# Transformer tower: window attention, full attention with corner bias, gated FFN

A Trainium2 kernel in raw Bass, and a series of changes to it. Each change is traced through the code, then its result is given.

The stages run one after another, each with its own semaphores and on-chip tensors (`project_out` and `ffn` share `xnT` and `gate`), and each engine's program orders itself against the others only by counted waits. In `full_attention` 56 halves (8 phases of 7) each compute 100 scores on PE, which ACT turns into `prob` by `Exp`, Pool sums into `tile_sum` and PE weighs with `values` into `ps_o`. During one half PE also runs `fill` and DVE runs `take` for the next half: 714 entries per phase pass through the rotating banks of `ps_m`, giving row maxima and, by "turn" transposes, the shift rows that SP copies into `queries`. `s_ready` and `exp_done` guard the banks of `ps_s`, `m_ready` and `m_used` those of `ps_m`, and `q_in`, `k_in`, `v_in` and `shift_in` count DMA arrivals. DVE also copies `ps_o` into `out` and takes reciprocals of `den` in eight pieces, after which Pool normalizes and SP stores.

## The inputs

The reference program's inputs, by name, type and shape:

~~~text
x: float32 [4, 256, 56, 56]
L0_tok_w1: float32 [768, 256]
L0_tok_b1: float32 [768]
L0_tok_w2: float32 [256, 256]
L0_tok_b2: float32 [256]
L0_tok_pos_emb: float32 [7, 7]
L0_attn_qkv_w: float32 [256, 768]
L0_attn_qkv_b: float32 [768]
L0_attn_proj_w: float32 [256, 256]
L0_attn_proj_b: float32 [256]
L0_attn_rpb_table: float32 [127, 8]
L0_ffn_attention_mask: float32 [8, 1, 1, 4096]
L0_ffn_wr: float32 [256, 1]
L0_ffn_br: float32 [1]
L0_ffn_w1: float32 [256, 1024]
L0_ffn_b1: float32 [1024]
L0_ffn_w2: float32 [1024, 256]
L0_ffn_b2: float32 [256]
~~~

## The kernel

This version passes the check below. Parts that the changes do not touch are left out, as marked.

~~~python
from contextlib import ExitStack
import concourse.bass as bass
from concourse import mybir
ALU = mybir.AluOpType
ACT = mybir.ActivationFunctionType
AX = mybir.AxisListType
F32 = mybir.dt.float32
F32R = mybir.dt.float32r
B = 4
C = 256
CT = C // 128
SIDE = 56
N = SIDE * SIDE
NH = 8
DH = C // NH
WS = 4
GROUP = SIDE // 2 * WS
UNIT = 2 * GROUP
UNITS = B * N // UNIT
HALFROW = SIDE // 2
CH = 448
CHUNKS = B * N // CH
PER_IMAGE = N // CH
QT = 112
NQ = CH // QT
G = 2
HG = NH // G
FIRST = 64
KT = 1 + (N - FIRST) // 128
SLOTS = 5
STACK = 3 * DH
HID = 4 * C
HT = HID // 128
KEEP = max(1, N // 2) - 1
REL = 127
NEG = -1.0e30
EPS = 1e-5
def view(dram, offset, dims):
    return bass.AP(dram.tensor, offset, dims)
ONE = 1
def start_counts(nc, sems, more=None):
    with nc.Block() as block:
        @block.vector
        def _(dve):
            for s in sems:
                dve.sem_inc(s, ONE)
            for s, uses in (more or {}).items():
                dve.sem_inc(s, uses)
def setup_tables(nc, d):
    with ExitStack() as ctx:
        sb = lambda n, s, t=F32: ctx.enter_context(nc.sbuf_tensor(n, s, t))
        sem = lambda n: ctx.enter_context(nc.semaphore(n))
# ... lines 53 to 66 left out
        def _(sp):
# ... lines 68 to 82 left out
            for v in (1, 3):
                for off in (half * GROUP, half):
                    for part in (0, 28):
                        sp.dma_start(table(v, off + part * GROUP, [[GROUP, 28], [1, 28]]), d.negs).then_inc(masked, 16)
                        sp.dma_start(table(v, off + part * GROUP + 28, [[GROUP, 28], [1, 28]]),
                                     d.negs).then_inc(masked, 16)
# ... lines 89 to 98 left out
        def _(act):
            act.dma_start(rel[:, :], d.rpb).then_inc(rel_in, 16)
            act.wait_ge(edge_set, 1)
            act.dma_start(view(d.skew, 0, [[128 * 257, NH], [257, 128], [1, 255]]),
                          edge[:, :].unsqueeze(1).broadcast_to([NH, 128, 255])).then_inc(skewed, 16)
            act.wait_ge(skewed, 16)
            act.dma_start(corner[:, :, :], view(d.skew, 127, [[256, 128], [128 * 257, NH], [1, 128]])
                          ).then_inc(corner_in, 16)
            act.wait_ge(hi_set, 1)
            act.wait_ge(lo_set, 1)
            for g in range(G):
                act.dma_start(d.corner[g, :, 0], corner_hi[:, g * HG:(g + 1) * HG, :].bitcast(F32)).then_inc(corner_out, 16)
                act.dma_start(d.corner[g, :, 1], corner_lo[:, g * HG:(g + 1) * HG, :].bitcast(F32)).then_inc(corner_out, 16)
            act.wait_ge(corner_out, 16 * 2 * G)
        @block.vector
        def _(dve):
            nc.vector.memset(neg[:, :, :], NEG).then_inc(neg_set, 1)
            nc.vector.memset(edge[:, :], 0.0).then_inc(edge_zero, 1)
            dve.wait_ge(rel_in, 16)
            dve.wait_ge(edge_zero, 1)
            nc.vector.tensor_scalar(edge[:, 0:REL], rel[:, :], rel[:, REL - 1:REL], None,
                                    ALU.subtract).then_inc(edge_set, 1)
            dve.wait_ge(corner_in, 16)
            nc.vector.tensor_copy(corner_hi[:, :, :], corner[:, :, :]).then_inc(hi_set, 1)
            dve.wait_ge(hi_set, 1)
            nc.vector.tensor_tensor(corner_lo[:, :, :], corner[:, :, :], corner_hi[:, :, :].bitcast(F32),
                                    ALU.subtract).then_inc(lo_set, 1)
def window_attention(nc, d):
    with ExitStack() as ctx:
        sb = lambda n, s, t=F32: ctx.enter_context(nc.sbuf_tensor(n, s, t))
        ps = lambda n, s: ctx.enter_context(nc.psum_tensor(n, s, F32))
        sems = []
        def sem(name):
            sems.append(ctx.enter_context(nc.semaphore(name)))
            return sems[-1]
# ... lines 134 to 165 left out
        JOBS = 2 * CT + 2
        SCALE = 1.0 / float(DH) ** 0.5
        @block.sync
        def _(sp):
# ... lines 170 to 176 left out
            for u in range(2):
                sp.dma_start(xT[u][:, :, :], d.x[u]).then_inc(x_in[u], 16)
            def pair(m, last_row):
                sp.wait_ge(logit_ready, ONE + 4 * m)
                for half in range(2):
# ... lines 182 to 207 left out
        def _(pool):
            nc.gpsimd.memset(ident[:, :], 0.0).then_inc(id_zero, 1)
            pool.wait_ge(id_zero, ONE + 1)
            nc.gpsimd.affine_select(out=ident[:, :], in_=ident[:, :], compare_op=ALU.not_equal, fill=1.0, base=0,
                                    pattern=[[-1, 128]], channel_multiplier=1).then_inc(id_set, 1)
            nc.gpsimd.memset(ones[:, :], 1.0).then_inc(ones_set, 1)
            def shift(k, p):
                pool.wait_ge(top_ready, ONE + k + 1)
                nc.gpsimd.tensor_tensor(logit[p][:, :, :], logit[p][:, :, :],
                                        top[p][:, :].unsqueeze(2).broadcast_to([GROUP, NH, GROUP]),
                                        ALU.subtract).then_inc(shifted, 1)
            with pool.Fori(0, UNITS // 2) as m:
                for k in range(4):
                    shift(4 * m + k, k % 2)
        @block.tensor
        def _(pe):
# ... lines 224 to 237 left out
            def project_v(n, u, half):
# ... lines 239 to 243 left out
                mm.then_inc(qkv_ready, 1)
            def scores(n, u, half):
                k = 2 * n + half
                pe.wait_ge(logit_ready, ONE + k)
# ... lines 248 to 302 left out
        def _(dve):
            dve.wait_ge(consts_in, ONE + 16 * (3 + 2 * CT))
            def logits(n, u, half):
# ... lines 306 to 315 left out
                dve.wait_ge(logit_ready, ONE + k + 1)
                nc.vector.tensor_reduce(top[half][:, :], logit[half][:, :, :], AX.X, ALU.max).then_inc(top_ready, 1)
            def keep_v(n, u):
                for half in range(2):
# ... lines 320 to 393 left out
def project_qkv(nc, d):
    with ExitStack() as ctx:
        sb = lambda n, s, t=F32: ctx.enter_context(nc.sbuf_tensor(n, s, t))
        ps = lambda n, s: ctx.enter_context(nc.psum_tensor(n, s, F32))
        sems = []
        def sem(name):
            sems.append(ctx.enter_context(nc.semaphore(name)))
            return sems[-1]
# ... lines 402 to 437 left out
        QK = 2 * CT
        SCALE = float(DH) ** -0.5
        @block.sync
        def _(sp):
# ... lines 442 to 450 left out
            def stores(m):
                sp.wait_ge(h_kept, ONE + 2 * m + 2)
                sp.dma_start(d.h1[m], h1[:, :, :]).then_inc(h_out, 16)
                for job in range(QK):
                    sp.wait_ge(hi_ready, ONE + QK * m + job + 1)
                    sp.dma_start((d.q, d.k)[job // CT][job % CT, 0][:, bass.ds(m * CH, CH)], hi[job % 2][:, :].bitcast(F32)).then_inc(parts_out[job % 2], 16)
                    sp.wait_ge(lo_ready, ONE + QK * m + job + 1)
                    sp.dma_start((d.q, d.k)[job // CT][job % CT, 1][:, bass.ds(m * CH, CH)], lo[job % 2][:, :].bitcast(F32)).then_inc(parts_out[job % 2], 16)
                sp.wait_ge(v_kept, ONE + 2 * m + 2)
                sp.dma_start(d.v[m].rearrange("(i p) c -> p i c", p=QT), v[:, :, :]).then_inc(v_out, 16)
# ... lines 461 to 475 left out
        def _(pool):
            nc.gpsimd.memset(ident[:, :], 0.0).then_inc(id_zero, 1)
            pool.wait_ge(id_zero, ONE + 1)
            nc.gpsimd.affine_select(out=ident[:, :], in_=ident[:, :], compare_op=ALU.not_equal, fill=1.0, base=0,
                                    pattern=[[-1, 128]], channel_multiplier=1).then_inc(id_set, 1)
            nc.gpsimd.memset(minus_half[:, :], -0.5).then_inc(half_set, 1)
            pool.wait_ge(half_set, ONE + 1)
            def root(m):
                pool.wait_ge(veps_ready, ONE + m + 1)
                nc.gpsimd.tensor_tensor(rstd[:, :], veps[:, :], minus_half[:, :], ALU.pow).then_inc(rstd_ready, 1)
            def low(m, job):
                pool.wait_ge(hi_ready, ONE + QK * m + job + 1)
                pool.wait_ge(parts_out[job % 2], ONE + 32 * (QK // 2 * m + job // 2))
                nc.gpsimd.tensor_tensor(lo[job % 2][:, :], full[job % 2][:, :], hi[job % 2][:, :].bitcast(F32),
                                        ALU.subtract).then_inc(lo_ready, 1)
            root(0)
            with pool.Fori(0, CHUNKS - 1) as m:
                root(m + 1)
                for job in range(QK):
                    low(m, job)
            for job in range(QK):
                low(CHUNKS - 1, job)
# ... lines 498 to 597 left out
        def _(act):
            def keep_xT(m):
                act.wait_ge(v_ready, ONE + 2 * m)
                for c in range(CT):
                    act.wait_ge(xT_ready, ONE + CT * m + c + 1)
                    nc.scalar.activation(xnT[:, c, :], ps_x[:, c, 0:CH], ACT.Copy).then_inc(xT_kept, 1)
            def keep(m):
                for job in range(QK):
                    act.wait_ge(q_ready, ONE + QK * m + job + 1)
                    act.wait_ge(lo_ready, ONE + QK * m + job - job % 2)
                    nc.scalar.activation(full[job % 2][:, :], ps_q[:, job % 2, 0:CH], ACT.Identity,
                                         bias=bias_col[:, job:job + 1],
                                         scale=SCALE if job < CT else 1.0).then_inc(full_ready, 1)
            act.wait_ge(bias_set, ONE + 1)
            keep_xT(0)
            with act.Fori(0, CHUNKS - 1) as m:
                keep(m)
                keep_xT(m + 1)
            keep(CHUNKS - 1)
BLK = 128
AHEAD = 5 * BLK
PHASES = B * G
GROUP_BLOCKS = [range(-(-7 * s // 2), -(-7 * (s + 1) // 2)) for s in range(PER_IMAGE)]
TILE_BLOCK = [7 * s // 2 for s in range(PER_IMAGE)]
MAX_EACH = HG * PER_IMAGE
SPILLS = [10, 22, 10, 22, 10, 22, 16]
TURN_AFTER = 3
SUM_TILES = [(1, 2, 3, 4)] + [(t, t + 1, t + 2) for t in range(5, 23, 3)] + [(23, 24)]
def max_entries():
    entries, ends = [], []
    for s, blocks in enumerate(GROUP_BLOCKS):
        entries += [("max", s, blocks[0], j, c) for j in range(HG) for c in range(PER_IMAGE)]
        for p in range(2):
            entries += [("max", s, r, j, c) for r in blocks[1:] for j in (2 * p, 2 * p + 1) for c in range(PER_IMAGE)]
            entries.append(("turn", s, p))
    for e in [e for e in entries if e[0] == "turn"]:
        at = entries.index(e)
        entries.remove(e)
        entries.insert(min(len(entries), at + TURN_AFTER), e)
    maxes, need = 0, [MAX_EACH * (blocks[-1] + 1) + spill for blocks, spill in zip(GROUP_BLOCKS, SPILLS)]
    need[-1] -= SPILLS[-1]
    for n, e in enumerate(entries):
        maxes += e[0] == "max"
        if maxes == need[len(ends)] and (n + 1 == len(entries) or entries[n + 1][0] == "max"):
            ends.append(n + 1)
    begins = [SPILLS[-1]] + ends[:-1]
    slots = [[(e, 0) for e in range(a, z)] for a, z in zip(begins, ends)]
    slots[-1] += [(e, 1) for e in range(SPILLS[-1])]
    return entries, slots
def full_attention(nc, d):
    with ExitStack() as ctx:
        sb = lambda n, s, t=F32: ctx.enter_context(nc.sbuf_tensor(n, s, t))
        ps = lambda n, s: ctx.enter_context(nc.psum_tensor(n, s, F32))
        sems = []
        def sem(name):
            sems.append(ctx.enter_context(nc.semaphore(name)))
            return sems[-1]
        keys = [sb(f"keys{u}", [STACK + 1, HG, N], F32R) for u in range(2)]
        queries = [sb(f"queries{u}", [STACK + 1, HG, AHEAD], F32R) for u in range(2)]
        values = [sb(f"values{u}", [128, KT, HG * DH]) for u in range(2)]
        corner_hi = sb("corner_hi3", [128, HG, BLK], F32R)
        corner_lo = sb("corner_lo3", [128, HG, BLK], F32R)
        prob = sb("prob3", [128, SLOTS, HG, CH])
        tile_sum = [sb(f"tile_sum{i}", [128, HG, CH]) for i in range(2)]
        ident = sb("ident3", [128, 128])
        ident_r = sb("ident_r", [128, 128], F32R)
        ones = sb("ones3", [128, 2, DH])
        tops = sb("tops", [BLK, HG, 4, PER_IMAGE])
        shift = sb("shift", [BLK, 2, KT, 2])
        shift_rows = [sb(f"shift_rows{p}", [8, BLK], F32R) for p in range(2)]
        den = sb("den3", [128, CH])
        out = [sb(f"out{i}", [128, CH]) for i in range(2)]
        SB = 2
        MB = 4
        ps_s = ps("ps_s3", [128, SB, 512])
        ps_m = ps("ps_m", [128, MB, 512])
        ps_o = ps("ps_o", [128, 512])
        ps_d = ps("ps_d", [128, 512])
        s_ready, exp_done, tile_used, d_used, summed = (
            sem("s_ready3"), sem("exp_done"), sem("tile_used"), sem("d_used"), sem("summed"))
        m_ready, m_used, shift_ready = sem("m_ready"), sem("m_used"), sem("shift_ready")
        id_zero, id_set, idr_set, ones_set, rows_set, tops_set = (
            sem("id_zero3"), sem("id_set3"), sem("idr_set"), sem("ones_set3"), sem("rows_set"), sem("tops_set"))
        k_in = [[sem(f"k_in{u}_{j}") for j in range(HG)] for u in range(2)]
        v_in = [sem(f"v_in{u}") for u in range(2)]
        q_in = [[sem(f"q_in{v}_{pair}") for pair in range(2)] for v in range(2)]
        corner_in, ahead_in = sem("corner_in3"), sem("ahead_in")
        shift_in = [sem(f"shift_in{p}") for p in range(2)]
        o_kept, den_kept, recip_done, out_ready = sem("o_kept3"), sem("den_kept"), sem("recip_done"), sem("out_ready")
        out_out = [sem(f"out_out{u}") for u in range(2)]
        HALVES = PER_IMAGE * PHASES
        TILES = HG * KT
        SUMS = len(SUM_TILES)
        D_ITEMS = SUMS + 1
        BEHIND = SLOTS - 1
        RECIPS = 8
        NORMALIZE_AT = 21
        ROUND = G * PER_IMAGE
        entries, slots = max_entries()
        ENTRIES = len(entries)
        assert 2 * ENTRIES % MB == 0
        ADDS = [len(tiles) - 1 for tiles in SUM_TILES]
        ADDS_HALF = sum(ADDS)
        start_counts(nc, sems, {tile_used: BEHIND})
        block = ctx.enter_context(nc.Block())
        class Half:
            def __init__(self, n, k):
                q, r = divmod(k, ROUND)
                self.h = n * ROUND + k
                self.hm = r
                self.s = r % PER_IMAGE
                self.g = r // PER_IMAGE
                self.b = n + q
                self.p = n * G + (G * q + self.g)
                self.u = self.g
                self.v = r % 2
                self.has_before = not (n is FIRST_ROUND and k == 0)
                self.has_next = not (n is FIRST_ROUND and k == HALVES - 1)
        FIRST_ROUND = 0
        def halves(engine, half):
# ... lines 718 to 723 left out
        def after(x):
            n = Half(FIRST_ROUND, x.hm + 1)
            n.h = x.h + 1
            wraps = x.s == PER_IMAGE - 1
            n.p = x.p + int(wraps)
            n.b = x.b + int(wraps and x.g == 1)
            return n
        def last_phase(x):
            return isinstance(x.h, int) and x.h >= HALVES - PER_IMAGE
        def score_bank(hm, i):
            return (i + hm) % SB
        def bank_before(hm, i):
            if i >= SB:
                return i - SB + 1
            before = (hm - 1) % ROUND
            return max(k for k in range(TILES) if score_bank(before, k) == score_bank(hm, i)) + 1 - TILES
        def keys_of(t):
            return (0, FIRST) if t == 0 else (FIRST + 128 * (t - 1), 128)
        def entry_of_turn(s, p):
            return entries.index(("turn", s, p))
        def max_bank(u, e):
            return (e + u * ENTRIES) % MB
        def added(t):
            n = 0
            for tiles, adds in zip(SUM_TILES, ADDS):
                if t in tiles:
                    return n + max(1, tiles.index(t))
                n += adds
        @block.sync
        def _(sp):
            def load_keys(x, j):
                for row, part in ((0, 0), (DH, 1), (2 * DH, 0)):
                    sp.dma_start(keys[x.u][row:row + DH, j, :].bitcast(F32),
                                 d.k[x.g, part, j * DH:(j + 1) * DH, bass.ds(x.b * N, N)]).then_inc(k_in[x.u][j], 16)
            def load_values(x):
                cols = slice(x.g * HG * DH, (x.g + 1) * HG * DH)
                sp.dma_start(values[x.u][0:FIRST, 0, :], d.v_rows[x.b, 0:FIRST, cols]).then_inc(v_in[x.u], 16)
                sp.dma_start(values[x.u][:, 1:KT, :],
                             d.v_rows[x.b, FIRST:N, cols].rearrange("(t p) c -> p t c", p=128)).then_inc(v_in[x.u], 16)
            def load_queries(x):
                at = BLK * TILE_BLOCK[x.s]
                w = min(AHEAD, N - at)
                for pair in range(2):
                    rows = slice(2 * pair * DH, 2 * (pair + 1) * DH)
                    for row, part in ((0, 0), (DH, 0), (2 * DH, 1)):
                        sp.dma_start(queries[x.v][row:row + DH, 2 * pair:2 * pair + 2, 0:w].bitcast(F32),
                                     d.q[x.g, part, rows, bass.ds(x.b * N + at, w)].rearrange("(j d) n -> d j n", j=2)
                                     ).then_inc(q_in[x.v][pair], 16)
            def load_ahead(x):
                for row, part in ((0, 0), (DH, 0), (2 * DH, 1)):
                    sp.dma_start(queries[1 - x.v][row:row + DH, :, 4 * BLK:5 * BLK].bitcast(F32),
                                 d.q[x.g, part, :, bass.ds(x.b * N, BLK)].rearrange("(j d) n -> d j n", j=HG)
                                 ).then_inc(ahead_in, 16)
            def load_corner(x):
                sp.dma_start(corner_hi[:, :, :].bitcast(F32), d.corner[x.g, :, 0]).then_inc(corner_in, 16)
                sp.dma_start(corner_lo[:, :, :].bitcast(F32), d.corner[x.g, :, 1]).then_inc(corner_in, 16)
            def shifts(x, p):
                sp.wait_ge(m_used, ONE + ENTRIES * x.p + entry_of_turn(x.s, p) + 1)
                for j in range(2):
                    sp.dma_start(queries[x.v][STACK:STACK + 1, 2 * p + j, 0:4 * BLK].bitcast(F32),
                                 shift_rows[p][j:8:2, :].bitcast(F32)).then_inc(shift_in[p], 16)
            def store(x):
                sp.wait_ge(out_ready, ONE + x.h + 1)
                sp.dma_start(d.a2[G * PER_IMAGE * x.b + G * x.s + x.g], out[x.v][:, :]).then_inc(out_out[x.v], 16)
            def half(x):
                y = after(x)
                if x.has_next:
                    sp.wait_ge(s_ready, ONE + TILES * x.h)
                    load_queries(y)
                    if y.s == PER_IMAGE - 1 and not last_phase(y):
                        load_ahead(after(y))
                    more = not last_phase(x)
                    if more and x.s < HG:
                        load_keys(phase_after(x), x.s)
                    if more and x.s == 1:
                        load_corner(phase_after(x))
                    if more and x.s == HG:
                        load_values(phase_after(x))
                    shifts(y, 0)
                if x.has_before:
                    store(half_before(x))
                if x.has_next:
                    shifts(y, 1)
# ... lines 807 to 828 left out
        def _(pool):
# ... lines 830 to 840 left out
            def normalize(h, v):
                pool.wait_ge(recip_done, ONE + RECIPS * (h + 1))
                nc.gpsimd.tensor_tensor(out[v][:, :], out[v][:, :], den[:, :], ALU.mult).then_inc(out_ready, 1)
            def half(x):
                n = 0
                for k, tiles in enumerate(SUM_TILES):
                    if x.has_before or k > 1:
                        pool.wait_ge(d_used, ONE + x.h * D_ITEMS + (k if k > 1 else k - 1))
                    for before, t in zip(tiles, tiles[1:]):
                        pool.wait_ge(exp_done, ONE + x.h * TILES + HG * (t + 1))
                        left = prob[:, before % SLOTS, :, :]
                        if before != tiles[0]:
                            pool.wait_ge(summed, ONE + x.h * ADDS_HALF + n)
                            left = tile_sum[k % 2][:, :, :]
                        nc.gpsimd.tensor_tensor(tile_sum[k % 2][:, :, :], left, prob[:, t % SLOTS, :, :],
                                                ALU.add).then_inc(summed, 1)
                        n += 1
                        if t == NORMALIZE_AT and x.has_before:
                            normalize(x.h - 1, 1 - x.v)
# ... lines 860 to 868 left out
        def _(pe):
            pe.wait_ge(idr_set, ONE + 1)
            def score(x, t, j):
                at, k = keys_of(t)
                i = HG * t + j
                if t == 0 and j % 2 == 0:
                    pe.wait_ge(shift_in[j // 2], ONE + 32 * (x.h + 1))
                if x.has_before or i >= SB:
                    pe.wait_ge(exp_done, ONE + x.h * TILES + bank_before(x.hm, i))
                o = ps_s[0:k, score_bank(x.hm, i), :]
                last = t == KT - 1 and x.s == 0
                own = (CH * x.s) % BLK
                mm = nc.tensor.matmul(o[:, 0:CH], keys[x.u][:, j, at:at + k], queries[x.v][:, j, own:own + CH],
                                      start=True, stop=not last, skip_group_check=last)
                if last:
                    for part in (corner_hi, corner_lo):
                        mm = nc.tensor.matmul(o[:, 0:BLK], ident_r[:, :], part[:, j, :],
                                              start=False, stop=part is corner_lo, skip_group_check=True)
                mm.then_inc(s_ready, 1)
            def weigh(x, t):
                pe.wait_ge(exp_done, ONE + x.h * TILES + HG * (t + 1))
                if t == 0:
                    pe.wait_ge(o_kept, ONE + x.h)
                    if x.s == 0:
                        pe.wait_ge(v_in[x.u], ONE + 32 * (x.b + 1))
                for j in range(HG):
                    mm = nc.tensor.matmul(ps_o[j * DH:(j + 1) * DH, 0:CH], values[x.u][:, t, j * DH:(j + 1) * DH],
                                          prob[:, t % SLOTS, j, :], start=(t == 0), stop=(t == KT - 1))
                mm.then_inc(tile_used, 1)
            def total(x, k):
                if k == 0:
                    pe.wait_ge(den_kept, ONE + x.h)
                else:
                    pe.wait_ge(summed, ONE + x.h * ADDS_HALF + sum(ADDS[:k]))
                for j in range(HG):
                    moving = prob[:, 0, j, :] if k == 0 else tile_sum[(k - 1) % 2][:, j, :]
                    mm = nc.tensor.matmul(ps_d[j * DH:(j + 1) * DH, 0:CH], ones[:, int(k > 0), :], moving,
                                          start=(k == 0), stop=(k == SUMS))
                mm.then_inc(d_used, 1)
            def fill(y, e, next_phase):
                kind, group, *what = entries[e]
                p, u = y.p + next_phase, (y.u + next_phase) % 2
                if not (isinstance(p, int) and p == 0 and e < MB):
                    pe.wait_ge(m_used, ONE + ENTRIES * p + e - MB + 1)
                if kind == "turn":
                    pair, = what
                    pe.wait_ge(shift_ready, ONE + 2 * PER_IMAGE * p + 2 * group + pair + 1)
                    base = TILE_BLOCK[group]
                    nc.tensor.transpose(ps_m[0:8, max_bank(u, e), 0:BLK],
                                        shift[:, pair, base:base + 4, :].rearrange("q b j -> q (b j)"),
                                        ident[:, :]).then_inc(m_ready, 1)
                    return
                r, j, c = what
                v = (y.v + group + PER_IMAGE * next_phase - y.s) % 2
                very_first = isinstance(p, int) and p == 0 and group == 0
                ahead = r == GROUP_BLOCKS[group][0] and not very_first
                if group == 0 and r == 0 and c == 0:
                    pe.wait_ge(k_in[u][j], ONE + 48 * (y.b + int(next_phase and y.g == 1) + 1))
                    if j == 0 and not very_first:
                        pe.wait_ge(ahead_in, ONE + 48 * p)
                if j % 2 == 0 and c == 0 and r == (0 if very_first else GROUP_BLOCKS[group][1]):
                    pe.wait_ge(q_in[v][j // 2], ONE + 24 * (y.h - y.v) + 48)
                tile = queries[1 - v if ahead else v]
                at = 4 * BLK if ahead else BLK * (r - TILE_BLOCK[group])
                rows = min(BLK, N - BLK * r)
                corner = r == 0 and c == PER_IMAGE - 1
                if corner and j == 0:
                    pe.wait_ge(corner_in, ONE + 32 * (p + 1))
                o = ps_m[0:rows, max_bank(u, e), :]
                mm = nc.tensor.matmul(o[:, 0:CH], tile[0:STACK, j, at:at + rows], keys[u][0:STACK, j, c * CH:(c + 1) * CH],
                                      start=True, stop=not corner, skip_group_check=corner)
                if corner:
                    mm = nc.tensor.matmul(o[:, CH - BLK:CH], corner_hi[:, j, :], ident_r[:, :],
                                          start=False, stop=True, skip_group_check=True)
                mm.then_inc(m_ready, 1)
            bursts = {i: [] for i in range(TILES)}
            for t in range(0, KT, 2):
                i = HG * min(t + 2, KT) + 3
                bursts[i % TILES] += [(weigh, k, i >= TILES) for k in range(t, min(t + 2, KT))]
            bursts[HG * 4 + 3].append((total, 0, False))
            for k, tiles in enumerate(SUM_TILES):
                i = HG * tiles[-1] + 15
                while not bursts[i % TILES]:
                    i += 1
                bursts[i % TILES].append((total, k + 1, i >= TILES))
            for i in bursts:
                bursts[i].sort(key=lambda item: not item[2])
            def half(x):
                y = after(x)
                slot = [(e, n) for e, n in slots[y.s] if not (n and last_phase(y))] if x.has_next else []
                done = 0
                for i in range(TILES):
                    score(x, i // HG, i % HG)
                    while done < len(slot) and (done + 1) * TILES <= (i + 1) * len(slot):
                        fill(y, *slot[done])
                        done += 1
                    for what, k, of_before in bursts[i]:
                        if not of_before:
                            what(x, k)
                        elif x.has_before:
                            what(before(x), k)
            def before(x):
# ... lines 971 to 979 left out
            weigh(end, KT - 1)
            for i in range(TILES):
                for what, k, of_before in bursts[i]:
                    if of_before and what is total:
                        total(end, k)
        @block.scalar
        def _(act):
            def keep_den(h):
                act.wait_ge(d_used, ONE + D_ITEMS * (h + 1))
                act.wait_ge(out_ready, ONE + h)
                nc.scalar.activation(den[:, :], ps_d[:, 0:CH], ACT.Copy).then_inc(den_kept, 1)
            def half(x):
                for t in range(KT):
                    at, k = keys_of(t)
                    act.wait_ge(tile_used, ONE + x.h * KT + t)
                    if t > SLOTS:
                        act.wait_ge(summed, ONE + x.h * ADDS_HALF + added(t - SLOTS))
                    elif t == SLOTS:
                        act.wait_ge(d_used, ONE + x.h * D_ITEMS + 1)
                    elif x.has_before:
                        act.wait_ge(summed, ONE + (x.h - 1) * ADDS_HALF + added(t + KT - SLOTS))
                    for j in range(HG):
                        i = HG * t + j
                        act.wait_ge(s_ready, ONE + x.h * TILES + i + 1)
                        nc.scalar.activation(prob[0:k, t % SLOTS, j, :], ps_s[0:k, score_bank(x.hm, i), 0:CH],
                                             ACT.Exp).then_inc(exp_done, 1)
                    if t == 3 and x.has_before:
                        keep_den(x.h - 1)
            halves(act, half)
            keep_den(HALVES - 1)
        @block.vector
        def _(dve):
            def take(y, e, next_phase):
                kind, group, *what = entries[e]
                p, u = y.p + next_phase, (y.u + next_phase) % 2
                dve.wait_ge(m_ready, ONE + ENTRIES * p + e + 1)
                if kind == "turn":
                    pair, = what
                    dve.wait_ge(shift_in[pair], ONE + 32 * y.h)
                    nc.vector.tensor_copy(shift_rows[pair][:, :], ps_m[0:8, max_bank(u, e), 0:BLK]).then_inc(m_used, 1)
                    return
                r, j, c = what
                blocks = GROUP_BLOCKS[group]
                rows = min(BLK, N - BLK * r)
                nc.vector.tensor_reduce(tops[0:rows, j, r - blocks[0], c:c + 1], ps_m[0:rows, max_bank(u, e), 0:CH],
                                        AX.X, ALU.max).then_inc(m_used, 1)
                if r == blocks[-1] and j % 2 == 1 and c == PER_IMAGE - 1:
                    pair = slice(j - 1, j + 1)
                    dve.wait_ge(m_used, ONE + ENTRIES * p + e + 1)
                    nc.vector.tensor_reduce(shift[:, j // 2, blocks[0]:blocks[-1] + 1, :].rearrange("q b j -> q j b"),
                                            tops[:, pair, 0:len(blocks), :],
                                            AX.X, ALU.max, negate=True).then_inc(shift_ready, 1)
            def keep_out(h, v):
                dve.wait_ge(tile_used, ONE + BEHIND + KT * (h + 1))
                dve.wait_ge(out_out[v], ONE + 8 * (h - v))
                nc.vector.tensor_copy(out[v][:, :], ps_o[:, 0:CH]).then_inc(o_kept, 1)
            def recip(h, piece):
                w = CH // RECIPS
                if piece == 0:
                    dve.wait_ge(den_kept, ONE + h + 1)
                nc.vector.reciprocal(den[:, piece * w:(piece + 1) * w],
                                     den[:, piece * w:(piece + 1) * w]).then_inc(recip_done, 1)
            KEEP_AT = 4
            RECIP_SCORES = [2 * HG * (k + 3) + HG for k in range(RECIPS)]
            def half(x):
                y = after(x)
                slot = [(e, n) for e, n in slots[y.s] if not (n and last_phase(y))] if x.has_next else []
                pieces = [scores * len(slot) // TILES for scores in RECIP_SCORES]
                for at in range(len(slot) + 1):
                    if at == KEEP_AT * int(x.has_next) and x.has_before:
                        keep_out(x.h - 1, 1 - x.v)
                    for piece in range(RECIPS):
                        if at == pieces[piece] and x.has_before:
                            recip(x.h - 1, piece)
                    if at < len(slot):
                        take(y, *slot[at])
            nc.vector.memset(tops[:, :, :, :], 0.0).then_inc(tops_set, 1)
            nc.vector.memset(shift[:, :, :, :], 0.0).then_inc(tops_set, 1)
            nc.vector.memset(ones[0:FIRST, 0, :], 1.0).then_inc(ones_set, 1)
            nc.vector.memset(ones[FIRST:128, 0, :], 0.0).then_inc(ones_set, 1)
            for u in range(2):
                nc.vector.memset(values[u][FIRST:128, 0, :], 0.0).then_inc(ones_set, 1)
            nc.vector.memset(prob[FIRST:128, 0, :, :], 0.0).then_inc(ones_set, 1)
            dve.wait_ge(tops_set, ONE + 2)
            for e in range(slots[0][-1][0] + 1):
                take(Half(FIRST_ROUND, 0), e, 0)
            halves(dve, half)
            end = HALVES - 1
            keep_out(end, end % 2)
            for piece in range(RECIPS):
                recip(end, piece)
def gated_ffn(nc, d):
    with ExitStack() as outer:
        osb = lambda n, s, t=F32: outer.enter_context(nc.sbuf_tensor(n, s, t))
        xnT = osb("xnT4", [128, CHUNKS, CT, CH])
        gate = osb("gate", [QT, B, PER_IMAGE * NQ])
        project_out(nc, d, xnT, gate)
        ffn(nc, d, xnT, gate)
def project_out(nc, d, xnT, gate):
    with ExitStack() as ctx:
        sb = lambda n, s, t=F32: ctx.enter_context(nc.sbuf_tensor(n, s, t))
        ps = lambda n, s: ctx.enter_context(nc.psum_tensor(n, s, F32))
        sems = []
        def sem(name):
            sems.append(ctx.enter_context(nc.semaphore(name)))
            return sems[-1]
        w = sb("w_proj", [128, CT, C])
        bias = sb("bias_proj", [QT, NQ, C])
# ... lines 1088 to 1211 left out
        def _(act):
            with act.Fori(0, CHUNKS) as m:
                for c in range(CT):
                    act.wait_ge(xT_ready, ONE + CT * (m + 1) + c + 1)
                    nc.scalar.activation(xnT[:, m, c, :], ps_x[:, c, 0:CH], ACT.Copy).then_inc(xT_kept, 1)
# ... lines 1217 to 1257 left out
def ffn(nc, d, xnT, gate):
    with ExitStack() as ctx:
        sb = lambda n, s, t=F32: ctx.enter_context(nc.sbuf_tensor(n, s, t))
        ps = lambda n, s: ctx.enter_context(nc.psum_tensor(n, s, F32))
        sems = []
        def sem(name):
            sems.append(ctx.enter_context(nc.semaphore(name)))
            return sems[-1]
        TILES = N // QT
# ... lines 1267 to 1294 left out
        OPS = 4 * TILES - 2
        BUFFER = [j % 2 for j in range(PER_IMAGE - 1)] + [2]
        USES = [BUFFER.count(i) for i in range(3)]
        @block.sync
        def _(sp):
            sp.dma_start(row[0][:, :], view(d.gate, 0, [[0, QT], [1, N]])).then_inc(row_in[0], 16)
            sp.dma_start(w_up[:, :, :], d.w_up.rearrange("(t p) n -> p t n", p=128)).then_inc(consts_in, 16)
            sp.dma_start(w_down[:, :, :], d.w_down.rearrange("(t p) n -> p t n", p=128)).then_inc(consts_in, 16)
            sp.dma_start(b_up[:, :], d.b_up.rearrange("(t p) -> p t", p=128),
                         allow_slow_non_contiguous=True).then_inc(consts_in, 16)
            sp.dma_start(b_down[:, :], view(d.b_down, 0, [[0, QT], [1, C]])).then_inc(consts_in, 16)
            sp.dma_start(row[1][:, :], view(d.gate, N, [[0, QT], [1, N]])).then_inc(row_in[1], 16)
            def load(m, i):
                sp.dma_start(base[i][:, :, :], d.base[m]).then_inc(base_in[i], 16)
            def store(m):
                sp.wait_ge(out_ready, ONE + NQ * (m + 1))
                sp.dma_start(d.out[m].rearrange("(i p) c -> p i c", p=QT), out[:, :, :]).then_inc(out_out, 16)
            def image(b, last=False):
                for j in range(PER_IMAGE):
                    after = [k for k in range(j + 1, j + 1 + PER_IMAGE) if BUFFER[k % PER_IMAGE] == BUFFER[j]][0]
                    store(PER_IMAGE * b + j)
                    if after < PER_IMAGE or not last:
                        load(PER_IMAGE * b + after, BUFFER[j])
            for j, i in [(0, 0), (1, 1), (PER_IMAGE - 1, 2)]:
                load(j, i)
            for b in range(B):
                if 2 <= b + 1 < B:
                    sp.wait_ge(counted, ONE + OPS * b)
                    sp.dma_start(row[(b + 1) % 2][:, :], view(d.gate, (b + 1) * N, [[0, QT], [1, N]])
                                 ).then_inc(row_in[(b + 1) % 2], 16)
                image(b, b == B - 1)
            sp.wait_ge(out_out, ONE + 16 * CHUNKS)
        @block.gpsimd
        def _(pool):
            nc.gpsimd.memset(earlier[:, :], 1.0).then_inc(tri_one, 1)
            pool.wait_ge(tri_one, ONE + 1)
            nc.gpsimd.affine_select(out=earlier[:, :], in_=earlier[:, :], compare_op=ALU.is_gt, fill=0.0, base=0,
                                    pattern=[[-1, QT]], channel_multiplier=1).then_inc(tri_set, 1)
        @block.tensor
        def _(pe):
            pe.wait_ge(consts_in, ONE + 64)
            def up(m, t):
                if t < 4:
                    pe.wait_ge(h_kept, ONE + HT * m)
                else:
                    pe.wait_ge(h_kept, ONE + HT * m + t - 3)
                for c in range(CT):
                    mm = nc.tensor.matmul(ps_h[:, t % 4, 0:CH], w_up[:, c, t * 128:(t + 1) * 128], xnT[:, m, c, :],
                                          start=(c == 0), stop=(c == CT - 1))
                mm.then_inc(h_ready, 1)
            def down(m, r):
                pe.wait_ge(h_kept, ONE + HT * (m + 1))
                pe.wait_ge(y_kept, ONE + NQ * m)
                for t in range(HT):
                    mm = nc.tensor.matmul(ps_y[0:QT, r, 0:C], hT[:, t, r * QT:(r + 1) * QT], w_down[:, t, :],
                                          start=(t == 0), stop=(t == HT - 1))
                mm.then_inc(y_ready, 1)
            with pe.Fori(0, CHUNKS) as m:
                for t in range(HT):
                    up(m, t)
                for r in range(NQ):
                    down(m, r)
        @block.scalar
        def _(act):
            act.wait_ge(consts_in, ONE + 64)
            with act.Fori(0, CHUNKS) as m:
                act.wait_ge(y_ready, ONE + NQ * m)
                for t in range(HT):
                    act.wait_ge(h_ready, ONE + HT * m + t + 1)
                    nc.scalar.activation(hT[:, t, :], ps_h[:, t % 4, 0:CH], ACT.Gelu_apprx_tanh,
                                         bias=b_up[:, t:t + 1]).then_inc(h_kept, 1)
        @block.vector
        def _(dve):
# ... lines 1368 to 1371 left out
            def compare(b, i):
                a, z = i * QT, (i + 1) * QT
                mine = own[:, i:i + 1]
                gates = row[b % 2]
                def tally(lo, hi, op, slot):
                    nc.vector.tensor_scalar(hits[:, i % 2, lo:hi], gates[:, lo:hi], mine, 0.0, op, ALU.add,
                                            accum_out=count[:, i, slot:slot + 1]).then_inc(counted, 1)
                if i > 1:
                    dve.wait_ge(counted, ONE + OPS * b + 4 * (i - 1) - 1)
# ... lines 1381 to 1431 left out
def vit_tower(nc, d):
    def scratch(name, shape, dt=F32):
        return nc.dram_tensor(name, shape, dt, kind="Internal").ap()
# ... lines 1435 to 1452 left out
def kernel(**inputs):
# ... lines 1454 to 1486 left out
    for name, a in arrays.items():
        a = np.ascontiguousarray(a)
        launch[f"in_{name}"] = a
        ap = nc.dram_tensor(f"in_{name}", a.shape, mb.dt.from_np(a.dtype), kind="ExternalInput").ap()
        d.__dict__[name] = ap
    d.out = nc.dram_tensor("out", (CHUNKS, CH, C), F32, kind="ExternalOutput").ap()
# ... lines 1493 to 1496 left out
~~~

## The check

Each version is built for the chip and then run in the instruction-level simulator with its race detector on. The run must end, and the outputs must be finite and agree with the reference within bounds. A version can fail by a data race (a PSUM bank conflict among them), a semaphore race, a deadlock, NaN or inf, wrong values, a read of memory that it has not written, or a refusal by the build. The simulator fills memory that was never written with NaN and refuses most reads of bytes that still belong to an earlier tile.

## Change 1, to the kernel above

~~~diff
--- before.py
+++ after.py
@@ -1039,20 +1039,18 @@
                     dve.wait_ge(den_kept, ONE + h + 1)
                 nc.vector.reciprocal(den[:, piece * w:(piece + 1) * w],
                                      den[:, piece * w:(piece + 1) * w]).then_inc(recip_done, 1)
-            KEEP_AT = 4
-            RECIP_SCORES = [2 * HG * (k + 3) + HG for k in range(RECIPS)]
+            FIRST_RECIP, RECIP_STEP, KEEP_AT = 24, 6, 4
             def half(x):
                 y = after(x)
                 slot = [(e, n) for e, n in slots[y.s] if not (n and last_phase(y))] if x.has_next else []
-                pieces = [scores * len(slot) // TILES for scores in RECIP_SCORES]
-                for at in range(len(slot) + 1):
+                for at in range(max(len(slot), FIRST_RECIP + RECIP_STEP * RECIPS)):
                     if at == KEEP_AT * int(x.has_next) and x.has_before:
                         keep_out(x.h - 1, 1 - x.v)
-                    for piece in range(RECIPS):
-                        if at == pieces[piece] and x.has_before:
-                            recip(x.h - 1, piece)
                     if at < len(slot):
                         take(y, *slot[at])
+                    piece, off = divmod(at - FIRST_RECIP, RECIP_STEP)
+                    if off == 0 and 0 <= piece < RECIPS and x.has_before:
+                        recip(x.h - 1, piece)
             nc.vector.memset(tops[:, :, :, :], 0.0).then_inc(tops_set, 1)
             nc.vector.memset(shift[:, :, :, :], 0.0).then_inc(tops_set, 1)
             nc.vector.memset(ones[0:FIRST, 0, :], 1.0).then_inc(ones_set, 1)
~~~

The change places the eight `recip` pieces of a half at fixed slot positions, from entry 24 in steps of six and after that position's `take`, instead of positions scaled by `TILES`. Two things are to be checked: whether every half with a predecessor, including one with an empty `slot`, issues all `RECIPS` pieces once, and whether the `den_kept` wait can be met while `m_used` stands at that entry.

`RECIPS` is 8, so the loop covers `max(len(slot), FIRST_RECIP + RECIP_STEP * RECIPS)`, at least 72 positions. `divmod(at - FIRST_RECIP, RECIP_STEP)` gives remainder 0 and a quotient from 0 to 7 at positions 24, 30, ..., 66 and nowhere else. Slots hold 92 to 108 entries and the last half has none; both reach position 66. Every half with a predecessor adds eight to `recip_done`, the amount `normalize` waits for.

At position 24 DVE has taken 25 entries of the slot. Four banks let `fill` go through the slot's entry 28, and with 108 entries PE meets entry 29 only after score 27. `keep_den(x.h - 1)` follows the exps of tile 3, which need scores 0 to 15, and the old half's last `total`, which `bursts` places at score 11. Its wait for `out_ready` needs `normalize(x.h - 2)`, fed by pieces that DVE finished one half before. None of these needs a later `take`, so `den_kept` arrives.

Verdict: it passes the check.

Result: the version passed the check.

## Change 2, on top of change 1

This one passes the check and is taken as given; a later change starts from it.

~~~diff
--- before.py
+++ after.py
@@ -620,8 +620,8 @@
 GROUP_BLOCKS = [range(-(-7 * s // 2), -(-7 * (s + 1) // 2)) for s in range(PER_IMAGE)]
 TILE_BLOCK = [7 * s // 2 for s in range(PER_IMAGE)]
 MAX_EACH = HG * PER_IMAGE
-SPILLS = [10, 22, 10, 22, 10, 22, 16]
-TURN_AFTER = 3
+SPILLS = [10, 16, 10, 16, 10, 16, 10]
+TURN_AFTER = 4
 SUM_TILES = [(1, 2, 3, 4)] + [(t, t + 1, t + 2) for t in range(5, 23, 3)] + [(23, 24)]
 def max_entries():
     entries, ends = [], []
@@ -667,8 +667,8 @@
         shift_rows = [sb(f"shift_rows{p}", [8, BLK], F32R) for p in range(2)]
         den = sb("den3", [128, CH])
         out = [sb(f"out{i}", [128, CH]) for i in range(2)]
-        SB = 2
-        MB = 4
+        SB = 3
+        MB = 3
         ps_s = ps("ps_s3", [128, SB, 512])
         ps_m = ps("ps_m", [128, MB, 512])
         ps_o = ps("ps_o", [128, 512])
@@ -679,8 +679,7 @@
         id_zero, id_set, idr_set, ones_set, rows_set, tops_set = (
             sem("id_zero3"), sem("id_set3"), sem("idr_set"), sem("ones_set3"), sem("rows_set"), sem("tops_set"))
         k_in = [[sem(f"k_in{u}_{j}") for j in range(HG)] for u in range(2)]
-        v_in = [sem(f"v_in{u}") for u in range(2)]
-        q_in = [[sem(f"q_in{v}_{pair}") for pair in range(2)] for v in range(2)]
+        v_in, q_in = [sem(f"v_in{u}") for u in range(2)], [sem(f"q_in{u}") for u in range(2)]
         corner_in, ahead_in = sem("corner_in3"), sem("ahead_in")
         shift_in = [sem(f"shift_in{p}") for p in range(2)]
         o_kept, den_kept, recip_done, out_ready = sem("o_kept3"), sem("den_kept"), sem("recip_done"), sem("out_ready")
@@ -763,12 +762,10 @@
             def load_queries(x):
                 at = BLK * TILE_BLOCK[x.s]
                 w = min(AHEAD, N - at)
-                for pair in range(2):
-                    rows = slice(2 * pair * DH, 2 * (pair + 1) * DH)
-                    for row, part in ((0, 0), (DH, 0), (2 * DH, 1)):
-                        sp.dma_start(queries[x.v][row:row + DH, 2 * pair:2 * pair + 2, 0:w].bitcast(F32),
-                                     d.q[x.g, part, rows, bass.ds(x.b * N + at, w)].rearrange("(j d) n -> d j n", j=2)
-                                     ).then_inc(q_in[x.v][pair], 16)
+                for row, part in ((0, 0), (DH, 0), (2 * DH, 1)):
+                    sp.dma_start(queries[x.v][row:row + DH, :, 0:w].bitcast(F32),
+                                 d.q[x.g, part, :, bass.ds(x.b * N + at, w)].rearrange("(j d) n -> d j n", j=HG)
+                                 ).then_inc(q_in[x.v], 16)
             def load_ahead(x):
                 for row, part in ((0, 0), (DH, 0), (2 * DH, 1)):
                     sp.dma_start(queries[1 - x.v][row:row + DH, :, 4 * BLK:5 * BLK].bitcast(F32),
@@ -907,34 +904,34 @@
                 mm.then_inc(d_used, 1)
             def fill(y, e, next_phase):
                 kind, group, *what = entries[e]
-                p, u = y.p + next_phase, (y.u + next_phase) % 2
+                p = y.p + next_phase
                 if not (isinstance(p, int) and p == 0 and e < MB):
                     pe.wait_ge(m_used, ONE + ENTRIES * p + e - MB + 1)
                 if kind == "turn":
                     pair, = what
                     pe.wait_ge(shift_ready, ONE + 2 * PER_IMAGE * p + 2 * group + pair + 1)
                     base = TILE_BLOCK[group]
-                    nc.tensor.transpose(ps_m[0:8, max_bank(u, e), 0:BLK],
+                    nc.tensor.transpose(ps_m[0:8, e % MB, 0:BLK],
                                         shift[:, pair, base:base + 4, :].rearrange("q b j -> q (b j)"),
                                         ident[:, :]).then_inc(m_ready, 1)
                     return
                 r, j, c = what
-                v = (y.v + group + PER_IMAGE * next_phase - y.s) % 2
+                u, v = (y.u + next_phase) % 2, (y.v + group + PER_IMAGE * next_phase - y.s) % 2
                 very_first = isinstance(p, int) and p == 0 and group == 0
                 ahead = r == GROUP_BLOCKS[group][0] and not very_first
                 if group == 0 and r == 0 and c == 0:
                     pe.wait_ge(k_in[u][j], ONE + 48 * (y.b + int(next_phase and y.g == 1) + 1))
                     if j == 0 and not very_first:
                         pe.wait_ge(ahead_in, ONE + 48 * p)
-                if j % 2 == 0 and c == 0 and r == (0 if very_first else GROUP_BLOCKS[group][1]):
-                    pe.wait_ge(q_in[v][j // 2], ONE + 24 * (y.h - y.v) + 48)
+                if j == 0 and c == 0 and r == (0 if very_first else GROUP_BLOCKS[group][1]):
+                    pe.wait_ge(q_in[v], ONE + 24 * (y.h - y.v) + 48)
                 tile = queries[1 - v if ahead else v]
                 at = 4 * BLK if ahead else BLK * (r - TILE_BLOCK[group])
                 rows = min(BLK, N - BLK * r)
                 corner = r == 0 and c == PER_IMAGE - 1
                 if corner and j == 0:
                     pe.wait_ge(corner_in, ONE + 32 * (p + 1))
-                o = ps_m[0:rows, max_bank(u, e), :]
+                o = ps_m[0:rows, e % MB, :]
                 mm = nc.tensor.matmul(o[:, 0:CH], tile[0:STACK, j, at:at + rows], keys[u][0:STACK, j, c * CH:(c + 1) * CH],
                                       start=True, stop=not corner, skip_group_check=corner)
                 if corner:
@@ -1011,17 +1008,17 @@
         def _(dve):
             def take(y, e, next_phase):
                 kind, group, *what = entries[e]
-                p, u = y.p + next_phase, (y.u + next_phase) % 2
+                p = y.p + next_phase
                 dve.wait_ge(m_ready, ONE + ENTRIES * p + e + 1)
                 if kind == "turn":
                     pair, = what
                     dve.wait_ge(shift_in[pair], ONE + 32 * y.h)
-                    nc.vector.tensor_copy(shift_rows[pair][:, :], ps_m[0:8, max_bank(u, e), 0:BLK]).then_inc(m_used, 1)
+                    nc.vector.tensor_copy(shift_rows[pair][:, :], ps_m[0:8, e % MB, 0:BLK]).then_inc(m_used, 1)
                     return
                 r, j, c = what
                 blocks = GROUP_BLOCKS[group]
                 rows = min(BLK, N - BLK * r)
-                nc.vector.tensor_reduce(tops[0:rows, j, r - blocks[0], c:c + 1], ps_m[0:rows, max_bank(u, e), 0:CH],
+                nc.vector.tensor_reduce(tops[0:rows, j, r - blocks[0], c:c + 1], ps_m[0:rows, e % MB, 0:CH],
                                         AX.X, ALU.max).then_inc(m_used, 1)
                 if r == blocks[-1] and j % 2 == 1 and c == PER_IMAGE - 1:
                     pair = slice(j - 1, j + 1)
~~~

## Change 3, to the kernel above

~~~diff
--- before.py
+++ after.py
@@ -620,8 +620,8 @@
 GROUP_BLOCKS = [range(-(-7 * s // 2), -(-7 * (s + 1) // 2)) for s in range(PER_IMAGE)]
 TILE_BLOCK = [7 * s // 2 for s in range(PER_IMAGE)]
 MAX_EACH = HG * PER_IMAGE
-SPILLS = [10, 22, 10, 22, 10, 22, 16]
-TURN_AFTER = 3
+SPILLS = [10, 16, 10, 16, 10, 16, 10]
+TURN_AFTER = 4
 SUM_TILES = [(1, 2, 3, 4)] + [(t, t + 1, t + 2) for t in range(5, 23, 3)] + [(23, 24)]
 def max_entries():
     entries, ends = [], []
@@ -667,8 +667,8 @@
         shift_rows = [sb(f"shift_rows{p}", [8, BLK], F32R) for p in range(2)]
         den = sb("den3", [128, CH])
         out = [sb(f"out{i}", [128, CH]) for i in range(2)]
-        SB = 2
-        MB = 4
+        SB = 3
+        MB = 3
         ps_s = ps("ps_s3", [128, SB, 512])
         ps_m = ps("ps_m", [128, MB, 512])
         ps_o = ps("ps_o", [128, 512])
@@ -695,7 +695,7 @@
         ROUND = G * PER_IMAGE
         entries, slots = max_entries()
         ENTRIES = len(entries)
-        assert 2 * ENTRIES % MB == 0
+        assert ENTRIES % MB == 0
         ADDS = [len(tiles) - 1 for tiles in SUM_TILES]
         ADDS_HALF = sum(ADDS)
         start_counts(nc, sems, {tile_used: BEHIND})
@@ -741,8 +741,6 @@
             return (0, FIRST) if t == 0 else (FIRST + 128 * (t - 1), 128)
         def entry_of_turn(s, p):
             return entries.index(("turn", s, p))
-        def max_bank(u, e):
-            return (e + u * ENTRIES) % MB
         def added(t):
             n = 0
             for tiles, adds in zip(SUM_TILES, ADDS):
@@ -907,19 +905,19 @@
                 mm.then_inc(d_used, 1)
             def fill(y, e, next_phase):
                 kind, group, *what = entries[e]
-                p, u = y.p + next_phase, (y.u + next_phase) % 2
+                p = y.p + next_phase
                 if not (isinstance(p, int) and p == 0 and e < MB):
                     pe.wait_ge(m_used, ONE + ENTRIES * p + e - MB + 1)
                 if kind == "turn":
                     pair, = what
                     pe.wait_ge(shift_ready, ONE + 2 * PER_IMAGE * p + 2 * group + pair + 1)
                     base = TILE_BLOCK[group]
-                    nc.tensor.transpose(ps_m[0:8, max_bank(u, e), 0:BLK],
+                    nc.tensor.transpose(ps_m[0:8, e % MB, 0:BLK],
                                         shift[:, pair, base:base + 4, :].rearrange("q b j -> q (b j)"),
                                         ident[:, :]).then_inc(m_ready, 1)
                     return
                 r, j, c = what
-                v = (y.v + group + PER_IMAGE * next_phase - y.s) % 2
+                u, v = (y.u + next_phase) % 2, (y.v + group + PER_IMAGE * next_phase - y.s) % 2
                 very_first = isinstance(p, int) and p == 0 and group == 0
                 ahead = r == GROUP_BLOCKS[group][0] and not very_first
                 if group == 0 and r == 0 and c == 0:
@@ -934,7 +932,7 @@
                 corner = r == 0 and c == PER_IMAGE - 1
                 if corner and j == 0:
                     pe.wait_ge(corner_in, ONE + 32 * (p + 1))
-                o = ps_m[0:rows, max_bank(u, e), :]
+                o = ps_m[0:rows, e % MB, :]
                 mm = nc.tensor.matmul(o[:, 0:CH], tile[0:STACK, j, at:at + rows], keys[u][0:STACK, j, c * CH:(c + 1) * CH],
                                       start=True, stop=not corner, skip_group_check=corner)
                 if corner:
@@ -1011,17 +1009,17 @@
         def _(dve):
             def take(y, e, next_phase):
                 kind, group, *what = entries[e]
-                p, u = y.p + next_phase, (y.u + next_phase) % 2
+                p = y.p + next_phase
                 dve.wait_ge(m_ready, ONE + ENTRIES * p + e + 1)
                 if kind == "turn":
                     pair, = what
                     dve.wait_ge(shift_in[pair], ONE + 32 * y.h)
-                    nc.vector.tensor_copy(shift_rows[pair][:, :], ps_m[0:8, max_bank(u, e), 0:BLK]).then_inc(m_used, 1)
+                    nc.vector.tensor_copy(shift_rows[pair][:, :], ps_m[0:8, e % MB, 0:BLK]).then_inc(m_used, 1)
                     return
                 r, j, c = what
                 blocks = GROUP_BLOCKS[group]
                 rows = min(BLK, N - BLK * r)
-                nc.vector.tensor_reduce(tops[0:rows, j, r - blocks[0], c:c + 1], ps_m[0:rows, max_bank(u, e), 0:CH],
+                nc.vector.tensor_reduce(tops[0:rows, j, r - blocks[0], c:c + 1], ps_m[0:rows, e % MB, 0:CH],
                                         AX.X, ALU.max).then_inc(m_used, 1)
                 if r == blocks[-1] and j % 2 == 1 and c == PER_IMAGE - 1:
                     pair = slice(j - 1, j + 1)
~~~

The change gives `ps_s` and `ps_m` three banks each, replaces `max_bank` by `e % MB` with a stricter assert on `ENTRIES`, and alters `SPILLS` and `TURN_AFTER`. Two things are to be checked: whether `ENTRIES` is a multiple of three, so that the `m_used` wait frees the right `ps_m` bank across phases, and whether `bank_before` names the last user of each `ps_s` bank across halves and rounds.

The seven groups hold 25 blocks of 28 maxima and two turns each: 700 + 14 = 714 entries, and 714 = 3 × 238, so the assert holds. Position 714p + e in the whole stream has remainder `e % MB`. The `m_used` wait asks for all entries through 714p + e - 3, the one that last used this bank, and only the first three are exempt. All four uses of `max_bank` are replaced. The second turns of groups 0, 1 and 2 stand at entries 117, 203 and 317, before their slots end at 124, 216 and 324; groups 3 to 5 repeat this spacing, and group 6's stands at 713, before 714.

`score_bank` is (i + hm) mod 3. For i of 3 or more, `i - SB + 1` covers exps 0 to i - 3, the previous user. For i = 0, 1, 2 the search over the preceding half gives scores 97, 98, 99. At hm = 0, where the predecessor has hm 13, it gives 98, 99, 97. Adding `1 - TILES` turns each into that half's count, and ACT reads by the same `score_bank(x.hm, i)`.

Verdict: it passes the check.

Result: the version passed the check.

## Change 4, on top of change 3

~~~diff
--- before.py
+++ after.py
@@ -620,8 +620,8 @@
 GROUP_BLOCKS = [range(-(-7 * s // 2), -(-7 * (s + 1) // 2)) for s in range(PER_IMAGE)]
 TILE_BLOCK = [7 * s // 2 for s in range(PER_IMAGE)]
 MAX_EACH = HG * PER_IMAGE
-SPILLS = [10, 16, 10, 16, 10, 16, 10]
-TURN_AFTER = 4
+SPILLS = [10, 22, 10, 22, 10, 22, 16]
+TURN_AFTER = 3
 SUM_TILES = [(1, 2, 3, 4)] + [(t, t + 1, t + 2) for t in range(5, 23, 3)] + [(23, 24)]
 def max_entries():
     entries, ends = [], []
@@ -679,8 +679,7 @@
         id_zero, id_set, idr_set, ones_set, rows_set, tops_set = (
             sem("id_zero3"), sem("id_set3"), sem("idr_set"), sem("ones_set3"), sem("rows_set"), sem("tops_set"))
         k_in = [[sem(f"k_in{u}_{j}") for j in range(HG)] for u in range(2)]
-        v_in = [sem(f"v_in{u}") for u in range(2)]
-        q_in = [[sem(f"q_in{v}_{pair}") for pair in range(2)] for v in range(2)]
+        v_in, q_in = [sem(f"v_in{u}") for u in range(2)], [sem(f"q_in{u}") for u in range(2)]
         corner_in, ahead_in = sem("corner_in3"), sem("ahead_in")
         shift_in = [sem(f"shift_in{p}") for p in range(2)]
         o_kept, den_kept, recip_done, out_ready = sem("o_kept3"), sem("den_kept"), sem("recip_done"), sem("out_ready")
@@ -766,7 +765,7 @@
                     for row, part in ((0, 0), (DH, 0), (2 * DH, 1)):
                         sp.dma_start(queries[x.v][row:row + DH, 2 * pair:2 * pair + 2, 0:w].bitcast(F32),
                                      d.q[x.g, part, rows, bass.ds(x.b * N + at, w)].rearrange("(j d) n -> d j n", j=2)
-                                     ).then_inc(q_in[x.v][pair], 16)
+                                     ).then_inc(q_in[x.v], 16)
             def load_ahead(x):
                 for row, part in ((0, 0), (DH, 0), (2 * DH, 1)):
                     sp.dma_start(queries[1 - x.v][row:row + DH, :, 4 * BLK:5 * BLK].bitcast(F32),
@@ -925,7 +924,7 @@
                     if j == 0 and not very_first:
                         pe.wait_ge(ahead_in, ONE + 48 * p)
                 if j % 2 == 0 and c == 0 and r == (0 if very_first else GROUP_BLOCKS[group][1]):
-                    pe.wait_ge(q_in[v][j // 2], ONE + 24 * (y.h - y.v) + 48)
+                    pe.wait_ge(q_in[v], ONE + 48 * (y.h - y.v) + 48 * (1 + j // 2))
                 tile = queries[1 - v if ahead else v]
                 at = 4 * BLK if ahead else BLK * (r - TILE_BLOCK[group])
                 rows = min(BLK, N - BLK * r)
~~~

The change restores the earlier `SPILLS` and `TURN_AFTER` and lets both head pairs' query loads count on one `q_in` per buffer, with waits rewritten for the shared count. Two things are to be checked: whether the lower `q_in[v]` threshold can be reached only when the first pair's three DMAs have landed, and whether each turn still falls in the slot whose `shifts` call needs it.

`load_queries` starts three DMAs for pair 0 and then three for pair 1 with no wait between them, and each adds 16 to the one `q_in[x.v]`. For `y.h` = 1 and buffer 1, PE's wait at head 0 of block 5 is `ONE + 48 * (y.h - y.v) + 48 * (1 + j // 2)` = 49, while all six DMAs bring the semaphore to 97. The Trainium skill's DMA page says that a DMA's 16 increments come from engines that finish independently, and that DMAs in flight on one semaphore can fill each other's count. Pair 1's increments can therefore supply part or all of the 48. The head-0 matmul then reads `queries[1]` rows that have not landed. This is a semaphore race on a chip as well.

The turns are in place: the second ones stand at entries 116, 202, 316, 402, 516, 602 and 713, and the slots end at 124, 222, 324, 422, 524, 622 and 714, so each `shifts` call finds its turn in its own slot. Only the lower `q_in` threshold breaks.

Verdict: it fails with a semaphore race.

Result: the version failed with a semaphore race.

~~~text
SemaphoreRace: PE (I-3818) waits for semaphore $186 q_in1 >= 49, which can be met by SP (I-2128) (incremented it to 17), SP (I-2129) (incremented it to 33), SP (I-2130) (incremented it to 49) and also by SP (I-2131) (incremented it to 65), SP (I-2132) (incremented it to 81), SP (I-2133) (incremented it to 97): on hardware the wait may pass after either.
~~~

## Change 5, on top of change 2

~~~diff
--- before.py
+++ after.py
@@ -620,8 +620,8 @@
 GROUP_BLOCKS = [range(-(-7 * s // 2), -(-7 * (s + 1) // 2)) for s in range(PER_IMAGE)]
 TILE_BLOCK = [7 * s // 2 for s in range(PER_IMAGE)]
 MAX_EACH = HG * PER_IMAGE
-SPILLS = [10, 16, 10, 16, 10, 16, 10]
-TURN_AFTER = 4
+SPILLS = [10, 22, 10, 22, 10, 22, 16]
+TURN_AFTER = 3
 SUM_TILES = [(1, 2, 3, 4)] + [(t, t + 1, t + 2) for t in range(5, 23, 3)] + [(23, 24)]
 def max_entries():
     entries, ends = [], []
@@ -694,7 +694,7 @@
         ROUND = G * PER_IMAGE
         entries, slots = max_entries()
         ENTRIES = len(entries)
-        assert 2 * ENTRIES % MB == 0
+        assert ENTRIES % MB == 0
         ADDS = [len(tiles) - 1 for tiles in SUM_TILES]
         ADDS_HALF = sum(ADDS)
         start_counts(nc, sems, {tile_used: BEHIND})
@@ -740,8 +740,6 @@
             return (0, FIRST) if t == 0 else (FIRST + 128 * (t - 1), 128)
         def entry_of_turn(s, p):
             return entries.index(("turn", s, p))
-        def max_bank(u, e):
-            return (e + u * ENTRIES) % MB
         def added(t):
             n = 0
             for tiles, adds in zip(SUM_TILES, ADDS):
~~~

The change sets `SPILLS` and `TURN_AFTER` back to their earlier values, asserts `ENTRIES % MB == 0` and deletes `max_bank`. Two things are to be checked: whether the entries moved between slots still find their `queries`, `keys` and `q_in` counts right for the half that issues them, and whether `ENTRIES` is a multiple of `MB` with no use of `max_bank` left.

Spills are 10, 22 or 16 maxima, all inside the 28 of a group's first block. For group `y.s` + 1, `fill` computes v = 1 - `y.v`, so `queries[1 - v if ahead else v]` is `queries[y.v]`, whose full 48 was waited for at the second block of `y.s` (block 0 in the very first half) earlier in the slot. That second block stays in its own slot, so `y.h` in the `q_in[v]` threshold is right. The 16 entries of the next phase span heads 0 to 2. Head 0 waits for `ahead_in`, and each head's c = 0 entry waits for its `k_in[u][j]`. SP issued those keys at `x.s` = 0, 1 and 2 of the current phase, 48 per load. Turns still fall in their own slots: 116 before 124, 202 before 222.

`SPILLS` and `TURN_AFTER` only move entries, so `ENTRIES` stays 700 + 14 = 714 = 3 × 238 and the assert holds. In the version it starts from, both indices in `fill` and both in `take` are already `e % MB`. The deleted `max_bank` has no caller, and `m_used` still covers entry 714p + e - 3.

Verdict: it passes the check.

Result: the version passed the check.

## Change 6, to the kernel above

~~~diff
--- before.py
+++ after.py
@@ -934,7 +934,7 @@
                 corner = r == 0 and c == PER_IMAGE - 1
                 if corner and j == 0:
                     pe.wait_ge(corner_in, ONE + 32 * (p + 1))
-                o = ps_m[0:rows, max_bank(u, e), :]
+                o = ps_m[0:rows, e % MB, :]
                 mm = nc.tensor.matmul(o[:, 0:CH], tile[0:STACK, j, at:at + rows], keys[u][0:STACK, j, c * CH:(c + 1) * CH],
                                       start=True, stop=not corner, skip_group_check=corner)
                 if corner:
@@ -1011,7 +1011,7 @@
         def _(dve):
             def take(y, e, next_phase):
                 kind, group, *what = entries[e]
-                p, u = y.p + next_phase, (y.u + next_phase) % 2
+                p = y.p + next_phase
                 dve.wait_ge(m_ready, ONE + ENTRIES * p + e + 1)
                 if kind == "turn":
                     pair, = what
~~~

The change makes the maxima matmuls in `fill` write `ps_m` bank `e % MB` and removes the assignment of `u` in `take`, which still calls `max_bank(u, e)`. Two things are to be checked: whether `u` in `take` resolves to the parity of the entry's phase, and whether `take` reads each entry from the `ps_m` bank that `fill` wrote in every phase.

The body of `_(dve)` contains `for u in range(2):` around the memsets of `values`, so `u` is a local of `_(dve)`. `take` no longer assigns `u` and reads that variable. The loop ends before the first call of `take`, so `u` is 1 in every call, phase 0 included, and `max_bank(u, e)` is (e + 714) mod 4 = (e + 2) mod 4 throughout.

In phase 0 `fill` writes entry 0 to bank 0. `take` waits for `m_ready` at `ONE` + 1, which entry 0 alone meets, and then reduces `ps_m[0:rows, max_bank(u, e), 0:CH]`, bank 2. The first matmul into bank 2 is entry 2, two matmuls later, and no wait asks for it. The PSUM tensors of this stage take 2 + 4 + 1 + 1 = 8 banks, so those bytes still belong to whatever an earlier stage placed there, or were never written, and the read is refused. In phase 1, where 1 is the right parity, maxima would also be written at `e % MB` and read two banks on; phase 0's first entry is met before that.

Verdict: it reads memory that it has not written, or goes out of bounds.

Result: the version read memory that it had not written, or went out of bounds.

~~~text
RuntimeError: Attempt to read data for psum tensor ps_m (id: 9) accessed memory that's potentially conflicting with
  - ps_q2 (line 397, 
~~~
